# A change to a kernel

A Trainium2 kernel in raw Bass. Each change is traced through the code before it is run; then its result is given, and at the end why.

## The inputs

From the reference program:

~~~python
kernel_name = 'mk_xattn_ffn_d1_seqx_r4_22b2cf'
~~~

The reference program's inputs, by name, type and shape:

~~~text
x: float32 [16, 256, 256]
ctx_1024: float32 [16, 120, 256]
L0_xattn_Wq: float32 [256, 256]
L0_xattn_bq: float32 [256]
L0_xattn_Wk: float32 [256, 256]
L0_xattn_bk: float32 [256]
L0_xattn_Wv: float32 [256, 256]
L0_xattn_bv: float32 [256]
L0_ffn_Wr: float32 [8, 256]
L0_ffn_br: float32 [8]
L0_ffn_W1: float32 [8, 1024, 256]
L0_ffn_b1: float32 [8, 1024]
L0_ffn_W2: float32 [8, 256, 1024]
L0_ffn_b2: float32 [8, 256]
L0_ffn_ln_w: float32 [256]
L0_ffn_ln_b: float32 [256]
~~~

## The kernel

This version passes the check below. Parts that the changes do not touch are left out, as marked.

~~~python
from contextlib import ExitStack
import concourse.bass as bass
from concourse import mybir
F32 = mybir.dt.float32
F16 = mybir.dt.float16
BF16 = mybir.dt.bfloat16
I32 = mybir.dt.int32
U32 = mybir.dt.uint32
ALU = mybir.AluOpType
ACT = mybir.ActivationFunctionType
AX = mybir.AxisListType
P = 128
EPS_LN = 1e-5
EPS_FFN = 1e-12
W_SCALE = 64.0
def at_least(eng, sem, n):
    if not (isinstance(n, int) and n <= 0):
        eng.wait_ge(sem, n)
def alone(eng, sem, n, tally):
    if not (isinstance(n, int) and n <= 0):
        eng.wait_ge(sem, n)
        eng.sem_inc(tally, 1)
def build(nc, x, ctx_in, Wq, bq, Wk, bk, Wv, bv, Wr, br, W1, b1, W2, b2, ln_w, ln_b, out):
    NB, SQ, D = x.shape
    SK = ctx_in.shape[1]
    E, FF, _ = W1.shape
    KD = D // P
    KF = FF // P
    TJ = SQ // P
    NT = NB * TJ
    TOK = NB * SQ
    TOPK = 2
    TB = 2
    BT = TB * P
    BLOCKS = TOPK * TOK // BT + E - 1
    PER_EXPERT = TOK // BT
    TABLE = E * PER_EXPERT + E
    UNITS = TABLE * TB
    SCALE = float(D) ** -0.5
    assert KD == 2 and TJ == 2 and NB == 2 * E and BLOCKS % 2 == 1 and SK <= P
    slot_table = nc.dram_tensor("slot_table", (UNITS * P, 2), I32).ap()
    tokens_dram = nc.dram_tensor("tokens_dram", (TOK, D), F32).ap()
    expert_rows = nc.dram_tensor("expert_rows", (TOPK * TOK + UNITS * P, D), F32).ap()
# ... lines 44 to 47 left out
    w2_v = W2.rearrange("e (k p) f -> p e k f", p=P)
    tok_v = tokens_dram.rearrange("(b j p) d -> p b j d", p=P, j=TJ)
    first_v = expert_rows[0:TOK, :].rearrange("(b j p) d -> p b j d", p=P, j=TJ)
    second_v = expert_rows[TOK:2 * TOK, :].rearrange("(b j p) d -> p b j d", p=P, j=TJ)
    table_v = slot_table.rearrange("(t q) c -> t (q c)", q=P)
    with ExitStack() as stack:
        def sb(name, shape, dt=F32):
            return stack.enter_context(nc.sbuf_tensor(name, shape, dt))
        def sem(name):
            return stack.enter_context(nc.semaphore(name))
        def sem2(name):
            return [sem(f"{name}{i}") for i in range(2)]
        WE = KF * D
# ... lines 61 to 67 left out
        before = sb("before", [P, P], BF16)
# ... lines 69 to 90 left out
        PADS = -(-UNITS // P)
# ... lines 92 to 99 left out
        xn = [sb(f"xn{i}", [P, TJ, D]) for i in range(2)]
        xn2 = [sb(f"xn2_{i}", [P, TJ, D]) for i in range(2)]
        xnt = sb("xnt", [P, KD, SQ])
        work = sb("work", [P, KD * SQ + 2 * KD * SK + 2 * D + 2 * SK + TJ * SK + TJ * P])
        cut = [0]
        def piece(rows, cols):
            cut[0] += cols
            return work[0:rows, cut[0] - cols:cut[0]]
# ... lines 108 to 151 left out
        lnw_bc, lnb_bc = ctx_sb[0], ctx_sb[1]
        xg, y_sb = xn, xn2
        xparts = xnt[:, :, :].rearrange("p k q -> p (k q)").bitcast(F16).rearrange("p (i k q) -> p i k q", i=2, k=KD)
        xhi, xlo = xparts[:, 0, :, :], xparts[:, 1, :, :]
# ... lines 156 to 158 left out
        def by_batch(t):
            return t[:, :].bitcast(F32).rearrange("p (b j d) -> p b j d", b=NB, j=TJ)
# ... lines 161 to 169 left out
        bank = [stack.enter_context(nc.psum_tensor(f"bank{i}", [P, 512], F32)) for i in range(8)]
# ... lines 171 to 183 left out
        HB = len(f_h)
# ... lines 185 to 201 left out
        rn_ready = sem("rn_ready")
        xn2_ready = sem("xn2_ready")
        xn2_stored = sem2("xn2_stored")
        ctxt_mm = sem("ctxt_mm")
        ctxt_ready = sem("ctxt_ready")
# ... lines 207 to 216 left out
        pt_ready = sem("pt_ready")
        o_mm = sem("o_mm")
        x1_ready = sem("x1_ready")
        x2t_mm = sem("x2t_mm")
        xn2t_ready = sem("xn2t_ready")
        lg_mm = sem("lg_mm")
        chosen_ready = sem("chosen_ready")
        rank_mm = sem("rank_mm")
        slots_ready = sem("slots_ready")
        seen_ready = sem("seen_ready")
        rows_copied = sem("rows_copied")
        published = sem2("published")
        w_mm = sem("w_mm")
        whi_ready = sem("whi_ready")
        wlo_ready = sem("wlo_ready")
        count_mm = sem("count_mm")
        blocks_ready = sem("blocks_ready")
        gate_diff = sem("gate_diff")
        gate_exp = sem("gate_exp")
        idx_loaded = sem2("idx_loaded")
        gidx_ready = sem("gidx_ready")
        sidx_ready = sem("sidx_ready")
        b1_staged = sem("b1_staged")
        gathered = sem2("gathered")
        xg_mm = sem("xg_mm")
        xhi_ready = sem("xhi_ready")
        xlo_ready = sem("xlo_ready")
        h_mm = sem("h_mm")
        gelu_ready = sem("gelu_ready")
        hhi_ready = sem("hhi_ready")
        split_ready = sem("split_ready")
        y_mm = sem("y_mm")
        y_ready = sem("y_ready")
        scattered = sem2("scattered")
        rows_loaded = sem2("rows_loaded")
        z_ready = sem("z_ready")
        stats3 = sem("stats3")
        rn3_ready = sem("rn3_ready")
        zn_ready = sem("zn_ready")
        zw_ready = sem("zw_ready")
        o_ready = sem("o_ready")
        stored = sem2("stored")
        norm_self = sem("norm_self")
        tally_dve = sem("tally_dve")
        tally_pool = sem("tally_pool")
        stats_self = sem("stats_self")
        max_self = sem("max_self")
        top_self = sem("top_self")
        slot_self = sem("slot_self")
        z_self = sem("z_self")
        block = stack.enter_context(nc.Block())
        N_SMALL = 6
        PEEL = 8
        GROUPS = 3
        LATE = 4
        ROUTED = 64
        def group_of(t, project, i):
            if project is not None and i < GROUPS:
                m, p = project
                return GROUPS * (2 * m + p) + i, (i + p) % 2, p, p, m, i
            if isinstance(t, int) and NB < t <= NB + LATE:
                r = t - NB - 1
                return GROUPS * NB + 4 * r + i, i % 2, r % 2, r // 2, 4 * (r % 2) + i, GROUPS
            return None
        def steps(eng, step, last):
            def one(m, u):
                back = []
                for d in range(6):
                    t = 2 * m + u
                    inside = not isinstance(t, int) or 0 <= t - d < NB
                    back.append((m - (d + 1 - u) // 2, (u + d) % 2) if inside else None)
                step(2 * m + u, u, *back)
            for t in range(PEEL):
                one(t // 2, t % 2)
            with eng.Fori(PEEL // 2, NB // 2) as m:
                one(m, 0)
                one(m, 1)
            for t in range(NB, NB + last):
                one(t // 2, t % 2)
        @block.sync
        def _(sp):
            def load_rows_in(m, p):
                b = 2 * m + p
                at_least(sp, x_loaded[p], 16 * m)
                sp.dma_start(x1[:, bass.ds(b, 1), :, :].rearrange("p a j d -> p (a j) d"), x_v[:, bass.ds(b, 1), :, :].rearrange("p a j d -> p (a j) d")).then_inc(x_loaded[p], 16)
                at_least(sp, ctxt_mm, b - 1)
                sp.dma_start(ctx_sb[p][0:SK, :], ctx_v[:, bass.ds(b, 1), :].rearrange("p a d -> p (a d)")).then_inc(ctx_loaded[p], 16)
            def load_weights(m, p):
                b = 2 * m + p
                at_least(sp, w_mm, GROUPS * (b - 1))
                if p:
                    dst = stage[1][:, :].rearrange("p (k f) -> p k f", k=KD)[:, :, 0:GROUPS * 2 * P]
                    src = w2_v[:, bass.ds(m, 1), :, 0:GROUPS * 2 * P]
                else:
                    dst = stage[0][:, 0:GROUPS * 2 * D].rearrange("p (c d) -> p c d", d=D)
                    src = w1_v[:, bass.ds(m, 1), 0:GROUPS * 2, :]
                sp.dma_start(dst, src.rearrange("p a c d -> p (a c) d")).then_inc(w_loaded[p], 16)
            def load_late(r):
                sp.wait_ge(w_mm, GROUPS * (NB - 1) if r == 0 else GROUPS * NB + 4 * (r - 1))
                e = slice(4 * (r % 2), 4 * (r % 2) + 4)
                if r < 2:
                    dst = stage[r % 2][:, :].rearrange("p (e c d) -> p e c d", e=4, d=D)
                    src = w1_v[:, e, GROUPS * 2:, :]
                else:
                    dst = stage[r % 2][:, :].rearrange("p (e k f) -> p e k f", e=4, k=KD)
                    src = w2_v[:, e, :, GROUPS * 2 * P:]
                for a in range(4):
                    ins = sp.dma_start(dst[:, a], src[:, a]).then_inc(w_loaded[r % 2], 16)
            for w, src in enumerate((Wq, Wk, Wv)):
                sp.dma_start(wqkv[:, w, :, :], src.rearrange("(k p) d -> p k d", p=P)).then_inc(proj_w_loaded, 16)
            with nc.allow_non_contiguous_dma(reason="two short bias columns"):
                sp.dma_start(bqk[:, 0, :], bq.rearrange("(k p) -> p k", p=P)).then_inc(small_loaded, 16)
                sp.dma_start(bqk[:, 1, :], bk.rearrange("(k p) -> p k", p=P)).then_inc(small_loaded, 16)
            sp.dma_start(wr_in, Wr).then_inc(small_loaded, 16)
            sp.dma_start(b1_in, b1.rearrange("e (c p) -> (e c) p", p=P)).then_inc(small_loaded, 16)
            sp.dma_start(bv_bc[:, :], bv.partition_broadcast(P)).then_inc(small_loaded, 16)
            sp.dma_start(br_bc[:, :], br.partition_broadcast(P)).then_inc(small_loaded, 16)
            load_rows_in(0, 0)
            load_weights(0, 0)
            load_rows_in(0, 1)
            sp.wait_ge(consts_pool, 1)
            for i in range(PADS):
                n = min(P, UNITS - i * P)
                sp.dma_start(table_v[i * P:i * P + n, :], pad_rows[i][0:n].rearrange("p q c -> p (q c)")).then_inc(table_blank, 16)
            load_weights(0, 1)
            def load(t, u, measure, *later):
                m, p = measure
                b = 2 * m + p
                if not (isinstance(b, int) and b < 2):
                    load_rows_in(m, p)
                    load_weights(m, p)
            steps(sp, load, 0)
            for r in range(LATE):
                load_late(r)
            sp.wait_ge(ctxt_mm, NB)
            sp.dma_start(lnb_bc[:, :], ln_b.partition_broadcast(P)).then_inc(shift_loaded, 16)
            for p in range(2):
                sp.wait_ge(published[p], ROUTED * NB // 2)
            sp.wait_ge(blocks_ready, 1)
            def load_rows(m, p):
                j = 2 * m + p
                at_least(sp, idx_loaded[p], 16 * m)
                r = sp.value_load(row[0:1, bass.ds(j, 1)], min_val=0, max_val=TABLE - 1)
                sp.dma_start(idx_all[:, bass.ds(j, 1), :, :].rearrange("p a j c -> p (a j c)"),
                             slot_table[bass.ds(r * BT, BT), :].rearrange("(p j) c -> p (j c)", j=TB)).then_inc(idx_loaded[p], 16)
            for p in range(2):
                load_rows(0, p)
            sp.dma_start(b2_bc, b2.rearrange("e d -> (e d)").partition_broadcast(P)).then_inc(late_loaded, 16)
            sp.dma_start(lnw_bc[:, :], ln_w.partition_broadcast(P)).then_inc(late_loaded, 16)
            with sp.Fori(1, BLOCKS // 2) as m:
                load_rows(m, 0)
                load_rows(m, 1)
            load_rows(BLOCKS // 2, 0)
            sp.wait_ge(h_mm, HB * BLOCKS)
            def load_batch(m, p, dst, src):
                sp.dma_start(dst[:, bass.ds(2 * m + p, 1), :, :].rearrange("p a j d -> p (a j) d"),
                             src[:, bass.ds(2 * m + p, 1), :, :].rearrange("p a j d -> p (a j) d")).then_inc(rows_loaded[p], 16)
            for p in range(2):
                load_batch(0, p, residual, tok_v)
            sp.wait_ge(y_mm, HB * BLOCKS)
            sp.wait_ge(scattered[0], 16 * TB * (BLOCKS // 2 + 1))
            sp.wait_ge(scattered[1], 16 * TB * (BLOCKS // 2))
            def load_three(m, p):
                at_least(sp, rows_loaded[p], 48 * m)
                if not (isinstance(m, int) and m == 0):
                    load_batch(m, p, residual, tok_v)
                load_batch(m, p, first, first_v)
                load_batch(m, p, second, second_v)
            for m in range(2):
                for p in range(2):
                    load_three(m, p)
            with sp.Fori(2, NB // 2) as m:
                for p in range(2):
                    load_three(m, p)
            for p in range(2):
                sp.wait_ge(stored[p], 16 * NB // 2)
        @block.gpsimd
        def _(pool):
            for i in range(PADS):
                nc.gpsimd.iota(pad_rows[i][:, :, 0], [[1, P]], base=0, channel_multiplier=0)
                ins = nc.gpsimd.iota(pad_rows[i][:, :, 1], [[1, P]], base=TOPK * TOK + i * P * P, channel_multiplier=P)
            ins.then_inc(consts_pool, 1)
            nc.gpsimd.memset(ident[:, :], 0.0)
            nc.gpsimd.memset(before[:, :], 1.0)
            nc.gpsimd.memset(ones[:, :], 1.0)
            nc.gpsimd.memset(ones_bf[:, :], 1.0)
            nc.gpsimd.memset(seen[:, :], 0.0)
            nc.gpsimd.memset(minus_half[:, :, :], -0.5).then_inc(pool_self, 1)
            pool.wait_ge(pool_self, 1)
            nc.gpsimd.affine_select(out=ident[:, :], in_=ident[:, :], compare_op=ALU.not_equal, fill=1.0, base=0,
                                    pattern=[[-1, P]], channel_multiplier=1)
            nc.gpsimd.affine_select(out=before[:, :], in_=before[:, :], compare_op=ALU.is_gt, fill=0.0, base=0,
                                    pattern=[[1, P]], channel_multiplier=-1)
            nc.gpsimd.iota(iota8[:, :], [[1, E]], base=0, channel_multiplier=0, allow_small_or_imprecise_dtypes=True)
            nc.gpsimd.iota(slot0[:, :], [[TOK, E]], base=0, channel_multiplier=0, allow_small_or_imprecise_dtypes=True)
            nc.gpsimd.iota(jota[:, :], [[1, BLOCKS]], base=0, channel_multiplier=0, allow_small_or_imprecise_dtypes=True)
            nc.gpsimd.iota(ids[:, :, 0], [[P, NT], [0, TOPK]], base=0, channel_multiplier=1)
            nc.gpsimd.iota(ids[:, :, 1], [[P, NT], [TOK, TOPK]], base=0, channel_multiplier=1).then_inc(consts_pool, 1)
            tick = [1]
            def then_self(ins):
                tick[0] += 1
                ins.then_inc(pool_self, 1)
                pool.wait_ge(pool_self, tick[0])
            def norm(count, mean, var, nmu, ve, half, scale, shift, eps, ready):
                nc.gpsimd.tensor_scalar(nmu, mean, -1.0, None, ALU.mult)
                nc.gpsimd.tensor_scalar(ve, var, eps, None, ALU.add).then_inc(norm_self, 1)
                pool.wait_ge(norm_self, 2 * count + 1)
                nc.gpsimd.tensor_tensor(scale, ve, half, ALU.pow).then_inc(norm_self, 1)
                pool.wait_ge(norm_self, 2 * count + 2)
                nc.gpsimd.tensor_tensor(shift, nmu, scale, ALU.mult).then_inc(ready, 1)
            def step(t, u, measure, project, attend, renorm, route, publish):
                if measure is not None or renorm is not None:
                    w = slice(0 if measure is not None else 1, 2 if renorm is not None else 1)
                    at_least(pool, xn_ready, min(t - 1, NB) if isinstance(t, int) else t - 1)
                    at_least(pool, xn2_ready, t - 4)
                    alone(pool, stats_ready, t + 1, tally_pool)
                    norm(t, mv[u][:, w, :, 0], mv[u][:, w, :, 1], nmu[u][:, w, :], ve[u][:, w, :], minus_half[:, w, :],
                         rn[u][:, w, 0, :], rn[u][:, w, 1, :], EPS_LN, rn_ready)
                if publish is not None:
                    m, p = publish
                    b = 2 * m + p
                    n = TJ * TOPK
                    if isinstance(b, int) and b == 0:
                        pool.wait_ge(table_blank, 16 * PADS)
                    at_least(pool, published[p], ROUTED * m)
                    nc.gpsimd.tensor_copy(rows_now[p][:, :, :], ids[:, bass.ds(b * n, n), :]).then_inc(rows_copied, 1)
                    pool.wait_ge(rows_copied, b + 1)
                    alone(pool, slots_ready, b + 1, tally_pool)
                    for a in range(n):
                        nc.gpsimd.indirect_dma_start(
                            out=slot_table, out_offset=bass.IndirectOffsetOnAxis(ap=slots[p][:, a:a + 1], axis=0),
                            in_=rows_now[p][:, a, :], in_offset=None).then_inc(published[p], 16)
            steps(pool, step, 5)
            def fetch(m, p):
                j = 2 * m + p
                e = pool.value_load(eid[0:1, bass.ds(j, 1)], min_val=0, max_val=E - 1)
                pool.wait_ge(idx_loaded[p], 16 * (m + 1))
                at_least(pool, gathered[p], 16 * TB * m)
                nc.gpsimd.tensor_copy(gidx[p][:, :], idx_all[:, bass.ds(j, 1), :, 0].rearrange("p a j -> p (a j)")).then_inc(gidx_ready, 1)
                pool.wait_ge(gidx_ready, j + 1)
                alone(pool, xg_mm, j - 1, tally_pool)
                for t in range(TB):
                    nc.gpsimd.indirect_dma_start(
                        out=xg[p][:, t, :], out_offset=None, in_=tokens_dram,
                        in_offset=bass.IndirectOffsetOnAxis(ap=gidx[p][:, t:t + 1], axis=0)).then_inc(gathered[p], 16)
                at_least(pool, gelu_ready, HB * (j - 1))
                nc.gpsimd.tensor_copy(b1s[p][:, :], b1t[:, bass.ds(e * KF, KF)]).then_inc(b1_staged, 1)
            def give(m, p):
                j = 2 * m + p
                at_least(pool, scattered[p], 16 * TB * m)
                nc.gpsimd.tensor_copy(sidx[p][:, :], idx_all[:, bass.ds(j, 1), :, 1].rearrange("p a j -> p (a j)")).then_inc(sidx_ready, 1)
                pool.wait_ge(sidx_ready, j + 1)
                alone(pool, y_ready, j + 1, tally_pool)
                for t in range(TB):
                    nc.gpsimd.indirect_dma_start(
                        out=expert_rows, out_offset=bass.IndirectOffsetOnAxis(ap=sidx[p][:, t:t + 1], axis=0),
                        in_=y_sb[p][:, t, :], in_offset=None).then_inc(scattered[p], 16)
            pool.wait_ge(blocks_ready, 1)
            pool.wait_ge(setup_ev, 5)
            for p in range(2):
                pool.wait_ge(xn2_stored[p], 16 * NB // 2)
            for n in range(3):
                fetch(n // 2, n % 2)
# ... lines 480 to 492 left out
            def finish(m, p):
                b = 2 * m + p
                at_least(pool, zn_ready, b - 1)
                alone(pool, rn3_ready, b, tally_pool)
                alone(pool, stats3, b + 1, tally_pool)
                norm(NB + 3 + b, mv3[p][:, :, 0], mv3[p][:, :, 1], nmu[0][:, 0, :], ve[0][:, 0, :], minus_half[:, 0, :],
                     rn3[p][:, 0, :], rn3[p][:, 1, :], EPS_FFN, rn3_ready)
            def add_up(m, p):
                b = 2 * m + p
                pool.wait_ge(zw_ready, b + 1)
                if isinstance(b, int) and b == 0:
                    pool.wait_ge(shift_added, NB)
                at_least(pool, stored[p], 16 * m)
                nc.gpsimd.tensor_tensor(o_sb[p], zw_sb[p], x1[:, bass.ds(b, 1), :, :].rearrange("p a j d -> p (a j) d"),
                                        ALU.add).then_inc(o_ready, 1)
# ... lines 508 to 520 left out
        def _(pe):
# ... lines 522 to 567 left out
            def turned(out, src, count):
                for k in range(KD):
                    for j in range(TJ):
                        ins = nc.tensor.transpose(out[:, k, j * P:(j + 1) * P], src[:, j, k * P:(k + 1) * P], ident[:, :])
                ins.then_inc(count, 1)
            def step(t, u, measure, project, attend, renorm, route, publish):
                if attend is not None:
                    ma, pa = attend
                    a = 2 * ma + pa
                    pe.wait_ge(xnt_ready, a + 1)
# ... lines 578 to 586 left out
                if project is not None:
# ... lines 588 to 593 left out
                    ins.then_inc(ctxt_mm, 1)
                if route is not None:
                    mr, pr = route
                    r = 2 * mr + pr
                    pe.wait_ge(xn2_ready, r + 1)
                    pe.wait_ge(xnt_ready, min(t - 1, NB) if isinstance(t, int) else t - 1)
                    turned(b_x, xn2[pr], x2t_mm)
                transpose_group(t, project, 0)
                if publish is not None:
                    mk, pk = publish
                    pe.wait_ge(chosen_ready, 2 * mk + pk + 1)
                    at_least(pe, seen_ready, 2 * mk + pk)
# ... lines 606 to 621 left out
                if project is not None:
# ... lines 623 to 626 left out
                    ins.then_inc(k_mm, 1)
                if attend is not None:
                    pe.wait_ge(exp_ready, a + 1)
                    for j in range(TJ):
                        ins = nc.tensor.transpose(b_pt[:, j, :], probs[:, j, :], ident[:, :])
                    ins.then_inc(pt_mm, 1)
                transpose_group(t, project, 1)
                if route is not None:
                    pe.wait_ge(xn2t_ready, r + 1)
                    at_least(pe, slot_self, 5 * r - 4)
# ... lines 637 to 640 left out
                    ins.then_inc(lg_mm, 1)
                if attend is not None:
                    pe.wait_ge(pt_ready, a + 1)
                    at_least(pe, x1_ready, a)
# ... lines 645 to 648 left out
                transpose_group(t, project, 3)
            steps(pe, step, 5)
            pe.wait_ge(seen_ready, NB)
            pe.wait_ge(slots_ready, NB)
            nc.tensor.matmul(bank[5][:, 0:E], ones_bf[:, :], seen[:, :], start=True, stop=True).then_inc(count_mm, 1)
            pe.wait_ge(xn2t_ready, NB)
            pe.wait_ge(wlo_ready, GROUPS * NB + 4 * LATE)
            pe.wait_ge(blocks_ready, 1)
            def turn(m, p):
                j = 2 * m + p
                pe.wait_ge(gathered[p], 16 * TB * (m + 1))
                at_least(pe, xlo_ready, j)
                for k in range(KD):
                    for t in range(TB):
                        ins = nc.tensor.transpose(f_x[:, k, t * P:(t + 1) * P], xg[p][:, t, k * P:(k + 1) * P], ident[:, :])
                ins.then_inc(xg_mm, 1)
            def weights_at(m, p):
                return pe.value_load(woff[0:1, bass.ds(2 * m + p, 1)], min_val=0, max_val=(E - 1) * WE)
            def up(m, p, at, after):
                j = 2 * m + p
                pe.wait_ge(xlo_ready, j + 1)
                for c in range(KF):
# ... lines 671 to 674 left out
                    if c == KF - 3:
                        later = weights_at(*after)
                    for k in range(KD):
                        col = bass.ds(at + (c * D + k * P), P)
                        nc.tensor.matmul(dst, w1hi[:, col], xhi[:, k, :], start=(k == 0), stop=False)
                        nc.tensor.matmul(dst, w1hi[:, col], xlo[:, k, :], start=False, stop=False)
                        ins = nc.tensor.matmul(dst, w1lo[:, col], xhi[:, k, :], start=False, stop=(k == KD - 1))
                    if c % 2 == 1:
                        ins.then_inc(h_mm, 1)
                return later
            def down(m, p, at, after=None, turned=None):
                j = 2 * m + p
                later = None
                at_least(pe, y_ready, j)
                for c in range(KF):
                    if c == KF // 2 and turned is not None:
                        turn(*turned)
                    if c % 2 == 0:
                        pe.wait_ge(split_ready, HB * j + c // 2 + 1)
                    if c == KF - 3 and after is not None:
                        later = weights_at(*after)
                    col = bass.ds(at + c * D, D)
                    for t in range(TB):
                        h = slice(c * BT + t * P, c * BT + (t + 1) * P)
                        nc.tensor.matmul(f_y[t], hhi[:, h], w2hi[:, col], start=(c == 0), stop=False)
                        nc.tensor.matmul(f_y[t], hhi[:, h], w2lo[:, col], start=False, stop=False)
                        ins = nc.tensor.matmul(f_y[t], hlo[:, h], w2hi[:, col], start=False, stop=(c == KF - 1))
                    if c % 2 == 1:
                        ins.then_inc(y_mm, 1)
                return later
            def pair(m):
                at = up(m, 1, weights_at(m, 1), (m, 0))
                at = down(m, 0, at, (m + 1, 0), turned=(m + 1, 0))
                at = up(m + 1, 0, at, (m, 1))
                down(m, 1, at, turned=(m + 1, 1))
            LAST = BLOCKS // 2 - 1
            turn(0, 0)
            up(0, 0, weights_at(0, 0), (0, 1))
            turn(0, 1)
            pair(0)
            with pe.Fori(1, LAST) as m:
                pair(m)
            at = up(LAST, 1, weights_at(LAST, 1), (LAST, 0))
            at = down(LAST, 0, at, (LAST + 1, 0), turned=(LAST + 1, 0))
            at = up(LAST + 1, 0, at, (LAST, 1))
            down(LAST, 1, at)
            down(LAST + 1, 0, weights_at(LAST + 1, 0))
        @block.scalar
        def _(act):
            act.wait_ge(setup_mm, 2)
            for c in range(KD):
                nc.scalar.copy(mt[:, c, :], bank[c][:, 0:D])
                ins = nc.scalar.copy(wv_ext[:, c, 0:D], bank[2 + c][:, 0:D])
            ins.then_inc(setup_ev, 1)
            act.wait_ge(setup_mm, 3)
            nc.scalar.copy(wrt[:, :, :], bank[4][:, 0:KD * E].rearrange("p (k e) -> p k e", k=KD))
            nc.scalar.copy(b1t[:, :], bank[4][:, 64:64 + E * KF]).then_inc(setup_ev, 1)
            act.wait_ge(setup_mm, 5)
            nc.scalar.copy(wv_ext[:, :, D], bank[5][:, 0:2])
            nc.scalar.copy(g_col[:, :], bank[5][:, 2:4])
            nc.scalar.copy(c_col[:, :], bank[5][:, 4:5]).then_inc(setup_ev, 1)
            act.wait_ge(setup_ev, 3)
            nc.scalar.activation(ident_c[:, :], ident[:, :], ACT.Identity, scale=c_col[:, 0:1]).then_inc(setup_ev, 2)
            act.wait_ge(setup_ev, 5)
            act.wait_ge(table_blank, 16 * PADS)
            def high_part(t, project, i):
                if group_of(t, project, i) is None:
                    return
                n, w, p, second_w, e, g = group_of(t, project, i)
                act.wait_ge(w_mm, n + 1)
                dst = w2hi if second_w else w1hi
                nc.scalar.activation(dst[:, bass.ds(e * WE + g * 512, 512)], b_w[w], ACT.Copy,
                                     scale=W_SCALE).then_inc(whi_ready, 1)
            def normalised(out, batch, u, which, done):
                for j in range(TJ):
                    ins = nc.scalar.activation(out[:, j, :], x1[:, bass.ds(batch, 1), j, :].rearrange("p a d -> p (a d)"),
                                               ACT.Identity, bias=rn[u][:, which, 1, j:j + 1], scale=rn[u][:, which, 0, j:j + 1])
                ins.then_inc(done, 1)
            def step(t, u, measure, project, attend, renorm, route, publish):
                if project is not None:
                    m, p = project
                    b = 2 * m + p
                    act.wait_ge(ctxt_mm, b + 1)
                    nc.scalar.copy(ctxt[:, :, :], b_ctxt).then_inc(ctxt_ready, 1)
                if route is not None:
                    mr, pr = route
                    r = 2 * mr + pr
                    act.wait_ge(x2t_mm, r + 1)
                    at_least(act, lg_mm, r)
                    nc.scalar.copy(xn2t[:, :, :], b_x).then_inc(xn2t_ready, 1)
                if attend is not None:
                    ma, pa = attend
                    a = 2 * ma + pa
                    act.wait_ge(max_ready, a + 1)
                    for j in range(TJ):
                        ins = nc.scalar.activation(probs[:, j, :], b_s[:, j, :], ACT.Exp, bias=neg[:, j:j + 1],
                                                   scale=SCALE, accum_out=psum_p[:, j:j + 1])
                    ins.then_inc(exp_ready, 1)
                high_part(t, project, 0)
                if project is not None:
                    act.wait_ge(xt_mm, b + 1)
                    nc.scalar.copy(xnt[:, :, :], b_x).then_inc(xnt_ready, 1)
                if project is not None:
                    act.wait_ge(k_mm, b + 1)
                    for c in range(KD):
                        ins = nc.scalar.activation(kt[:, c, :], b_kt[:, c, :], ACT.Identity, bias=g_col[:, c:c + 1])
                    ins.then_inc(kt_ready, 1)
                if attend is not None:
                    act.wait_ge(pt_mm, a + 1)
                    nc.scalar.copy(pt[:, :, :], b_pt).then_inc(pt_ready, 1)
                high_part(t, project, 1)
                if measure is not None:
                    mn, pn = measure
                    act.wait_ge(rn_ready, t + 1)
                    at_least(act, xt_mm, t - 1)
                    normalised(xn[pn], 2 * mn + pn, u, 0, xn_ready)
                high_part(t, project, 2)
                if renorm is not None:
                    ms, ps = renorm
                    n = 2 * ms + ps
                    act.wait_ge(rn_ready, t + 1)
                    at_least(act, x2t_mm, n - 1)
                    at_least(act, xn2_stored[ps], 16 * ms)
                    normalised(xn2[ps], n, u, 1, xn2_ready)
                high_part(t, project, 3)
                if renorm is not None:
                    act.wait_ge(xn2_ready, n + 1)
                    act.dma_start(tok_v[:, bass.ds(n, 1), :, :].rearrange("p a j d -> p (a j) d"), xn2[ps][:, :, :]).then_inc(xn2_stored[ps], 16)
            steps(act, step, 5)
            act.wait_ge(gate_diff, 1)
            nc.scalar.activation(gexp, gexp, ACT.Exp).then_inc(gate_exp, 1)
            nc.scalar.activation(c_col[:, :], c_col[:, :], ACT.Gelu)
            def x_high(m, p):
                j = 2 * m + p
                act.wait_ge(xg_mm, j + 1)
                at_least(act, h_mm, HB * j)
                nc.scalar.copy(xhi, f_x).then_inc(xhi_ready, 1)
            def gelu(m, p, q):
                j = 2 * m + p
                act.wait_ge(h_mm, HB * j + q + 1)
                if q == 0:
                    act.wait_ge(b1_staged, j + 1)
                at_least(act, split_ready, HB * (j - 1) + q + 1)
                for c in (2 * q, 2 * q + 1):
                    ins = nc.scalar.activation(h32[:, c * BT:(c + 1) * BT], f_h[q][:, (c % 2) * BT:(c % 2 + 1) * BT],
                                               ACT.Gelu, bias=b1s[p][:, c:c + 1], scale=1.0 / W_SCALE)
                ins.then_inc(gelu_ready, 1)
            def ahead(m1, p1, m2, p2):
                for q in range(HB):
                    gelu(m1, p1, q)
                x_high(m2, p2)
            x_high(0, 0)
            ahead(0, 0, 0, 1)
            ahead(0, 1, 1, 0)
            ahead(1, 0, 1, 1)
            with act.Fori(1, BLOCKS // 2 - 1) as m:
                ahead(m, 1, m + 1, 0)
                ahead(m + 1, 0, m + 1, 1)
            m = BLOCKS // 2 - 1
            ahead(m, 1, m + 1, 0)
            for q in range(HB):
                gelu(m + 1, 0, q)
            def normal(m, p):
                b = 2 * m + p
                act.wait_ge(rn3_ready, b + 1)
                at_least(act, zw_ready, b - 1)
                for j in range(TJ):
                    ins = nc.scalar.activation(zn_sb[p][:, j, :], z_sb[p][:, j, :], ACT.Identity,
                                               bias=rn3[p][:, 1, j:j + 1], scale=rn3[p][:, 0, j:j + 1])
                ins.then_inc(zn_ready, 1)
            def store(m, p):
                b = 2 * m + p
                act.wait_ge(o_ready, b + 1)
                act.dma_start(out_v[:, bass.ds(b, 1), :, :].rearrange("p a j d -> p (a j) d"), o_sb[p]).then_inc(stored[p], 16)
            normal(0, 0)
            normal(0, 1)
            with act.Fori(1, NB // 2) as m:
                for p in range(2):
                    normal(m, p)
                    store(m - 1, p)
            store(NB // 2 - 1, 0)
            store(NB // 2 - 1, 1)
        @block.vector
        def _(dve):
            tick = [0]
            def chain(ins):
                tick[0] += 1
                ins.then_inc(dve_self, 1)
                dve.wait_ge(dve_self, tick[0])
            dve.wait_ge(small_loaded, 16 * N_SMALL)
            nc.vector.tensor_copy(bq_rep, bqk[:, 0, :].unsqueeze(2).to_broadcast([P, KD, P])).then_inc(bq_spread, 1)
            def low_part(t, project, i):
                if group_of(t, project, i) is None:
                    return
                n, w, p, second_w, e, g = group_of(t, project, i)
                dve.wait_ge(whi_ready, n + 1)
                hi, lo = (w2hi, w2lo) if second_w else (w1hi, w1lo)
                col = bass.ds(e * WE + g * 512, 512)
                nc.vector.scalar_tensor_tensor(out=lo[:, col], in0=b_w[w], scalar=W_SCALE, in1=hi[:, col],
                                               op0=ALU.mult, op1=ALU.subtract).then_inc(wlo_ready, 1)
            def rows_of(batch, j):
                return x1[:, bass.ds(batch, 1), j, :].rearrange("p a d -> p (a d)")
            def step(t, u, measure, project, attend, renorm, route, publish):
                m, p = project or (0, 0)
                ma, pa = attend or (0, 0)
                mr, pr = route or (0, 0)
                mk, pk = publish or (0, 0)
                b, a, r, k = 2 * m + p, 2 * ma + pa, 2 * mr + pr, 2 * mk + pk
                if attend is not None:
                    dve.wait_ge(s_mm, a + 1)
                    nc.vector.tensor_reduce(top[:, :], b_s, AX.X, ALU.max).then_inc(max_self, 1)
                if publish is not None:
                    dve.wait_ge(rank_mm, k + 1)
                    nc.vector.tensor_tensor(slot_e[:, :, :], b_rank, slot0[:, :].unsqueeze(1).to_broadcast([P, TJ, E]), ALU.add).then_inc(slot_self, 1)
                    dve.wait_ge(chosen_ready, k + 1)
                    nc.vector.tensor_tensor(seen[:, :], seen[:, :], chosen[:, 0, :], ALU.add).then_inc(slot_self, 1)
                if attend is not None:
                    dve.wait_ge(max_self, 2 * a + 1)
                    nc.vector.tensor_scalar(neg[:, :], top[:, :], -SCALE, None, ALU.mult).then_inc(max_ready, 1)
                measured = [(w, 2 * z[0] + z[1]) for w, z in enumerate((measure, renorm)) if z is not None]
                if measured:
                    at_least(dve, rn_ready, t - 1)
                    if measure is not None:
                        alone(dve, x_loaded[measure[1]], 16 * (measure[0] + 1), tally_dve)
                    if renorm is not None:
                        alone(dve, x1_ready, t - 2, tally_dve)
                    for w, n in measured:
                        for j in range(TJ):
                            ins = nc.vector.bn_stats(st[u][:, w, j, :], rows_of(n, j))
                    ins.then_inc(stats_self, 1)
                if publish is not None:
                    dve.wait_ge(slot_self, 5 * k + 2)
                    nc.vector.tensor_tensor(seen[:, :], seen[:, :], chosen[:, 1, :], ALU.add).then_inc(seen_ready, 1)
                    for j in range(TJ):
                        ins = nc.vector.tensor_tensor(prod[:, j, :, :], oh[:, j, :, :],
                                                      slot_e[:, j, :].unsqueeze(1).to_broadcast([P, TOPK, E]), ALU.mult)
                        ins.then_inc(slot_self, 1)
                if measured:
                    alone(dve, stats_self, t + 1, tally_dve)
                    for w, n in measured:
                        for j in range(TJ):
                            ins = nc.vector.bn_aggr(mv[u][:, w, j, :], st[u][:, w, j, :])
                    ins.then_inc(stats_ready, 1)
                if publish is not None:
                    dve.wait_ge(slot_self, 5 * k + 4)
                    nc.vector.tensor_reduce(slotf[:, :], prod[:, :, :, :].rearrange("p j k e -> p (j k) e"), AX.X, ALU.add).then_inc(slot_self, 1)
                low_part(t, project, 0)
                if publish is not None:
                    at_least(dve, published[pk], ROUTED * mk)
                    dve.wait_ge(slot_self, 5 * k + 5)
                    nc.vector.tensor_copy(slots[pk][:, :], slotf[:, :]).then_inc(slots_ready, 1)
                if project is not None:
                    dve.wait_ge(v_mm, b + 1)
                    if isinstance(b, int) and b == 0:
                        dve.wait_ge(setup_ev, 5)
                    nc.vector.tensor_tensor(v_sb[p], b_v[:, 0:D], bv_bc[0:SK, :], ALU.add)
                    nc.vector.scalar_tensor_tensor(out=s_diag[p], in0=ident[0:SK, 0:SK], scalar=b_v[:, D:D + 1],
                                                   in1=ident_c[0:SK, 0:SK], op0=ALU.mult, op1=ALU.add).then_inc(v_ready, 1)
                if attend is not None:
                    dve.wait_ge(exp_ready, a + 1)
                    nc.vector.reciprocal(rinv[:, :], psum_p[:, :]).then_inc(max_self, 1)
                if route is not None:
                    dve.wait_ge(lg_mm, r + 1)
                    nc.vector.tensor_tensor(lg[:, :, :], b_lg, br_bc[:, :].unsqueeze(1).to_broadcast([P, TJ, E]), ALU.add).then_inc(top_self, 1)
                low_part(t, project, 1)
                if route is not None:
                    alone(dve, top_self, 5 * r + 1, tally_dve)
                    for j in range(TJ):
                        ins = nc.vector.max(mx[:, j, :], lg[:, j, :])
                    ins.then_inc(top_self, 1)
                if attend is not None:
                    dve.wait_ge(o_mm, a + 1)
                    dve.wait_ge(max_self, 2 * a + 2)
# ... lines 948 to 950 left out
                    ins.then_inc(x1_ready, 1)
                if route is not None:
                    alone(dve, top_self, 5 * r + 2, tally_dve)
                    for j in range(TJ):
# ... lines 955 to 959 left out
                low_part(t, project, 2)
                if route is not None:
                    dve.wait_ge(top_self, 5 * r + 4)
                    nc.vector.tensor_tensor(oh[:, :, :, :].rearrange("p j k e -> p (j k) e"),
                                            iota8[:, :].unsqueeze(1).to_broadcast([P, TJ * TOPK, E]),
                                            ixf[:, :, :].rearrange("p j k -> p (j k)").unsqueeze(2).to_broadcast([P, TJ * TOPK, E]),
                                            ALU.is_equal).then_inc(top_self, 1)
                if route is not None:
                    dve.wait_ge(top_self, 5 * r + 5)
                    nc.vector.tensor_tensor(chosen[:, :, :], oh[:, :, 0, :], oh[:, :, 1, :], ALU.add).then_inc(chosen_ready, 1)
                low_part(t, project, 3)
            steps(dve, step, 5)
            dve.wait_ge(count_mm, 1)
            chain(nc.vector.tensor_scalar(cnt, bank[5][:, 0:E], float(BT - 1), None, ALU.add))
# ... lines 974 to 998 left out
            dve.wait_ge(shift_loaded, 16)
            dve.wait_ge(xn2_ready, NB)
            with dve.Fori(0, NB) as b:
                xb = x1[:, bass.ds(b, 1), :, :].rearrange("p a j d -> p (a j) d")
                nc.vector.tensor_tensor(xb, xb, lnb_bc[:, :].unsqueeze(1).to_broadcast([P, TJ, D]), ALU.add).then_inc(shift_added, 1)
            def x_low(m, p):
                j = 2 * m + p
                dve.wait_ge(xhi_ready, j + 1)
                nc.vector.tensor_tensor(xlo, f_x, xhi, ALU.subtract).then_inc(xlo_ready, 1)
            def split(m, p, parts=range(HB)):
                j = 2 * m + p
                for q in parts:
                    s = slice(q * 2 * BT, (q + 1) * 2 * BT)
                    dve.wait_ge(gelu_ready, HB * j + q + 1)
                    at_least(dve, y_mm, HB * (j - 1) + q + 1)
                    nc.vector.tensor_copy(hhi[:, s], h32[:, s]).then_inc(hhi_ready, 1)
                    dve.wait_ge(hhi_ready, HB * j + q + 1)
                    nc.vector.tensor_tensor(hlo[:, s], h32[:, s], hhi[:, s], ALU.subtract).then_inc(split_ready, 1)
            def y_out(m, p):
                j = 2 * m + p
                e = dve.value_load(eid[0:1, bass.ds(j, 1)], min_val=0, max_val=E - 1)
                dve.wait_ge(y_mm, HB * (j + 1))
                at_least(dve, scattered[p], 16 * TB * m)
                for t in range(TB):
                    ins = nc.vector.scalar_tensor_tensor(out=y_sb[p][:, t, :], in0=f_y[t], scalar=1.0 / W_SCALE,
                                                         in1=b2_bc[:, bass.ds(e * D, D)], op0=ALU.mult, op1=ALU.add)
                ins.then_inc(y_ready, 1)
            def ahead(m1, p1, m2, p2):
                split(m1, p1, range(HB // 2))
                x_low(m2, p2)
                split(m1, p1, range(HB // 2, HB))
            x_low(0, 0)
            x_low(0, 1)
            split(0, 0)
            ahead(0, 1, 1, 0)
            dve.wait_ge(late_loaded, 32)
            y_out(0, 0)
            ahead(1, 0, 1, 1)
            y_out(0, 1)
            with dve.Fori(1, BLOCKS // 2 - 1) as m:
                ahead(m, 1, m + 1, 0)
                y_out(m, 0)
                ahead(m + 1, 0, m + 1, 1)
                y_out(m, 1)
            m = BLOCKS // 2 - 1
            ahead(m, 1, m + 1, 0)
            y_out(m, 0)
            split(m + 1, 0)
# ... lines 1047 to 1065 left out
            def measure_z(m, p):
                alone(dve, z_ready, 2 * m + p + 1, tally_dve)
                for j in range(TJ):
                    ins = nc.vector.bn_aggr(mv3[p][:, j, :], st3[p][:, j, :])
                ins.then_inc(stats3, 1)
            def affine(m, p):
                b = 2 * m + p
                dve.wait_ge(zn_ready, b + 1)
                at_least(dve, o_ready, b - 1)
                nc.vector.tensor_tensor(zw_sb[p], zn_sb[p], lnw_bc[:, :].unsqueeze(1).to_broadcast([P, TJ, D]),
                                        ALU.mult).then_inc(zw_ready, 1)
# ... lines 1077 to 1093 left out
_INS = ['x', 'ctx_1024', 'L0_xattn_Wq', 'L0_xattn_bq', 'L0_xattn_Wk', 'L0_xattn_bk', 'L0_xattn_Wv', 'L0_xattn_bv',
        'L0_ffn_Wr', 'L0_ffn_br', 'L0_ffn_W1', 'L0_ffn_b1', 'L0_ffn_W2', 'L0_ffn_b2', 'L0_ffn_ln_w', 'L0_ffn_ln_b']
_OUTS = [((16, 256, 256), 'float32')]
def kernel(**inputs):
# ... lines 1098 to 1103 left out
    for name in _INS:
        a = _np.ascontiguousarray(inputs[name])
        arrays[f"in_{name}_dram"] = a
        args.append(nc.dram_tensor(f"in_{name}_dram", a.shape, _mybir.dt.from_np(a.dtype), kind="ExternalInput").ap())
    for i, (shape, dtype) in enumerate(_OUTS):
        dt = _mybir.dt.from_np(_np.dtype(dtype))
        args.append(nc.dram_tensor(f"out_{i}_dram", shape, dt, kind="ExternalOutput").ap())
# ... lines 1111 to 1115 left out
~~~

## The check

Each version is built for the chip and then run in the instruction-level simulator with its race detector on. The run must end, and the outputs must be finite and agree with the reference within bounds. A version can fail by a data race, a semaphore race, a deadlock, NaN or inf, wrong values, a read of memory that it has not written, or a refusal by the build. The simulator fills memory that was never written with NaN and refuses most reads of bytes that still belong to an earlier tile. The race detector takes semaphore waits and drains, with what follows from them, as order. Queue order serves between TensorE's matmuls and transposes, except in the row-tile case below; on another engine it does not order a compute instruction's write after an earlier compute instruction's read, whatever the distance. It also counts as data races, when nothing orders them, two engines on one PSUM bank and 32-partition quadrant, reads included; two matmuls from different row tiles of one tiling mode into one bank and quadrant; and two Pool instructions in which different Q7 cores both read or both write the same 16 partitions, the cores being counted from each operand's start partition. A wait on an engine's compute instruction covers its earlier compute instructions. Most reads of SBUF or PSUM bytes last written under another tensor's name are refused, padding included.

## Change 1, to the kernel above

~~~diff
--- before.py
+++ after.py
@@ -339,13 +339,18 @@
                 n = min(P, UNITS - i * P)
                 sp.dma_start(table_v[i * P:i * P + n, :], pad_rows[i][0:n].rearrange("p q c -> p (q c)")).then_inc(table_blank, 16)
             load_weights(0, 1)
-            def load(t, u, measure, *later):
-                m, p = measure
-                b = 2 * m + p
-                if not (isinstance(b, int) and b < 2):
-                    load_rows_in(m, p)
-                    load_weights(m, p)
-            steps(sp, load, 0)
+            def step(t, u, measure, project, attend, renorm, route, publish):
+                ahead = measure is not None and not (isinstance(t, int) and t < 2)
+                if ahead:
+                    load_rows_in(*measure)
+                if route is not None:
+                    mr, pr = route
+                    r = 2 * mr + pr
+                    sp.wait_ge(xn2_ready, r + 1)
+                    sp.dma_start(tok_v[:, bass.ds(r, 1), :, :].rearrange("p a j d -> p (a j) d"), xn2[pr][:, :, :]).then_inc(xn2_stored[pr], 16)
+                if ahead:
+                    load_weights(*measure)
+            steps(sp, step, 4)
             for r in range(LATE):
                 load_late(r)
             sp.wait_ge(ctxt_mm, NB)
@@ -797,9 +802,6 @@
                     at_least(act, xn2_stored[ps], 16 * ms)
                     normalised(xn2[ps], n, u, 1, xn2_ready)
                 high_part(t, project, 3)
-                if renorm is not None:
-                    act.wait_ge(xn2_ready, n + 1)
-                    act.dma_start(tok_v[:, bass.ds(n, 1), :, :].rearrange("p a j d -> p (a j) d"), xn2[ps][:, :, :]).then_inc(xn2_stored[ps], 16)
             steps(act, step, 5)
             act.wait_ge(gate_diff, 1)
             nc.scalar.activation(gexp, gexp, ACT.Exp).then_inc(gate_exp, 1)
~~~

### Trace

1. Inventory of the diff.
 - Hunk 1 (sync): `load`, run by `steps(sp, load, 0)`, becomes `step`, run by `steps(sp, step, 4)`. It keeps `load_rows_in` (`x1`, `ctx_sb`, `x_loaded`, `ctx_loaded`) and `load_weights` (`stage`, `w_loaded`). Between them it adds a wait on `xn2_ready` and a DMA from `xn2[pr]` to `tok_v` that increments `xn2_stored[pr]`.
 - Hunk 2 (scalar): removes `act.wait_ge(xn2_ready, n + 1)` and the same DMA from the end of each ACT step.

2. Constants. The output shape is (16, 256, 256), so NB = 16, D = 256 and TJ = 2. `assert NB == 2 * E` gives E = 8. `GROUPS * NB` is 48 and LATE is 4. `back` holds batches t-0 to t-5: measure t, project t-1, attend t-2, renorm t-3, route t-4, publish t-5.

3. Number of stores. Route needs 0 <= t-4 < 16, so t = 4 to 19. `steps(sp, step, 4)` runs t = 0..7 peeled, 8..15 in the Fori, then 16..19. That makes 16 stores, eight per parity, so each `xn2_stored[p]` ends at 128 = `16 * NB // 2`, which is what Pool waits for. The count is right.

4. Are the loads unchanged? `ahead` is true for t = 2..15. For t >= 16, measure is None. Batches 0 and 1 are still loaded before `steps`. In the Fori t is an expression, so `isinstance` is false and `ahead` is true. The set of loads is the same.

5. Does the moved store read finished data? SP waits `xn2_ready >= r + 1`. ACT attaches that increment to the last activation of batch r in `normalised`, and a wait on it covers that engine's earlier instruction too. The read of `xn2[pr]` is ordered after the write.

6. Does the overwrite of `xn2[ps]` still wait for the store? ACT keeps `at_least(act, xn2_stored[ps], 16 * ms)`. For n = 2 that is 16 on parity 0, the store of batch 0. For n = 14 it is 112, which is seven stores. Could a later store fill this count? Store n is issued only after `xn2_ready >= n + 1`, which ACT reaches only after `16 * ms` has been met. One store per parity is in flight, so the Trainium skill's DMA page warning about two DMAs sharing one semaphore is not met.

7. Is the operand legal? A plain float32 copy from SBUF to DRAM from the SP queue involves no cast and no accumulate. The access patterns are those ACT used, with 128 partitions in dim 0.

8. First trips on SP. At t = 4 it loads rows of batch 4 (`ctxt_mm >= 3`, from PE step 3), waits `xn2_ready >= 1` (ACT step 3, renorm n = 0), stores, then waits `w_mm >= 9` for the weights of batch 4. Does ACT step 3 need anything SP has not issued? Its high parts are for project batch 2, whose weights were issued at SP step 2. Its measured rows are batch 3, issued at SP step 3. No cycle appears here.

9. Middle trip, t = 10. SP waits `xn2_ready >= 7`, produced at ACT step 9 with n = 6. ACT step 9 uses the groups of project batch 8, loaded at SP step 8, and `xn2_stored[0] >= 48`, that is stores 0, 2 and 4, of which batch 4 was stored at SP step 8. All of that precedes SP step 10.

10. Tail on SP. At t = 16 the wait is `xn2_ready >= 13` (ACT step 15). At t = 17 it is 14, from ACT step 16, where `group_of(16, project 15, i)` uses the weights of batch 15, loaded at SP step 15. At t = 18, r = 14 and the wait is `xn2_ready >= 15`. At t = 19 it is 16. Only after all four does SP reach `for r in range(LATE): load_late(r)`. Earlier, `steps(sp, load, 0)` ended at t = 15 and `load_late(0)` followed directly.

11. Who produces `xn2_ready` = 15? ACT at step 17, renorm n = 14. Inside that step the order is `high_part(t, project, 0)`, `high_part(t, project, 1)`, the measure part (absent), `high_part(t, project, 2)`, then the renorm block. At t = 17 project would be batch 16, so it is None, and `NB < t <= NB + LATE` holds. `group_of` gives r = 0, n = 48 + i, second_w = 0, group index GROUPS. ACT therefore runs `act.wait_ge(w_mm, 49)`, then 50 and 51, before it can normalise batch 14.

12. Who brings `w_mm` to 49? PE in `transpose_group(17, None, 0)`, whose body is left out. Its source is late group 0, the W1 chunks from `GROUPS * 2` onward for four experts. The printed code brings these into `stage[0]` only in `load_late(0)`. The previous load into `stage[0]` held `w1_v[:, m, 0:GROUPS * 2, :]` for batch 14, which is different data. In the kernel that passes, PE must therefore be held until `load_late(0)` lands, and `w_loaded[0]` is the semaphore that DMA increments. Batches 0..14 of parity 0 bring `w_loaded[0]` to 128, and the four DMAs of `load_late(0)` bring it to 192. The exact wait line is not printed, but the late group cannot be ordered after its data without one.

13. Could `load_late(0)` be issued in any other way? It sits in the SP program after `steps(sp, step, 4)`, and no other engine loads `stage`. SP executes its waits in program order, so the wait at t = 18 blocks it.

14. The cycle closes. SP at t = 18 waits for `xn2_ready >= 15`. ACT at step 17 waits for `w_mm >= 49` before making it. PE at step 17 waits for the late weights. Those weights are issued by SP after t = 19. No alternative producer exists for any of the three, so this does not depend on timing.

15. Was the removed ACT block free of this? There the store followed `high_part(t, project, 3)` on ACT, and SP had already passed on to `load_late`. The SP wait on `w_mm >= 45` for r = 0 is met by PE step 15. The new SP waits are what put an ACT result ahead of the late loads.

16. Does anything fail earlier? Steps 5 to 9 show the stores ordered on both sides through t = 17, and `tokens_dram` is read only after both `xn2_stored` waits. No race or unwritten read arises before the stall. The forecast is a hang in the pipeline tail: SP at t = 18, ACT at step 17 and PE at its first late weight group. The only reservation is the unseen body of `transpose_group`.

Verdict before the run: it deadlocks (chance of passing: 3 in 100).

### Result

The version deadlocked.

~~~text
DeadlockException: Deadlock detected!
simulate(): machine quiescent with 16 timeline(s) still parked — deadlock:
  Core 0: DVE waits for PE, PE waits for SP, SP waits for ACT, ACT waits for DVE.
  The program has branches, so an instruction said to be still to come may never run.
  Core 0: DVE is stuck at I-5967 (TensorTensor, kernel.py:890): rank_mm (Sem143) is 12 and
~~~

## Trying a fix

Step 14 found this cycle. DVE's `rank_mm` wait of 12 against 13 is publish k = 12 at t = 17, behind PE's first late group; ACT waits for DVE's `max_ready`. SP waits for ACT before `load_late(0)`. The message is cut after "and".

~~~diff
--- before.py
+++ after.py
@@ -351,7 +351,7 @@
                 if ahead:
                     load_weights(*measure)
+                if isinstance(t, int) and t >= NB:
+                    load_late(t - NB)
             steps(sp, step, 4)
-            for r in range(LATE):
-                load_late(r)
             sp.wait_ge(ctxt_mm, NB)
             sp.dma_start(lnb_bc[:, :], ln_b.partition_broadcast(P)).then_inc(shift_loaded, 16)
~~~

`load_late(0)` to `load_late(3)` now follow the stores of t = 16 to 19. The t = 18 store needs ACT step 17 and late group 0, already issued; t = 19 needs group 1. The late waits, 45, 48, 52 and 56 on `w_mm`, need only PE steps 15 to 18. Order and counts of weight loads stay unchanged. The left-out PE wait lines and a fault hidden behind the stall are the remaining risk, judged small. Chance of passing: 93 in 100.

The patched version passed the check.

The pass confirms that the cycle is gone and that no second fault hid behind it; the patched version was not run on a chip. The patch cures the fault and keeps every store on SP. It gives up some freedom: each late load now stands behind a store's `xn2_ready` wait, 13 for `load_late(0)`. Placing the call before `if route is not None:` would only take away the wait of the same step: `load_late(0)` would still stand behind the wait of 12 at t = 15. The cause's "behind PE's first late group" rests on the left-out `transpose_group`.

## Why change 1 failed

The rule comes from the code: each engine meets its waits in program order, so a load must not stand behind a wait whose result needs that load. Before the change the stores sat on ACT, and SP reached `load_late(0)` after t = 15 with only its `w_mm` wait ahead. A chip would hang too; the Trainium skill's page on debugging hangs names unsatisfiable semaphore waits as a cause. Not run on a chip.

The trace in hindsight. The forecast of a deadlock was right. Steps 10, 12 and 13 decided it: late loads behind SP's t = 18 wait, and PE needing them at step 17.

Step 11 is false in "Inside that step the order is `high_part(t, project, 0)`": the route and attend blocks come first, and ACT meets its `max_ready` wait before any `w_mm` wait. Step 14's "ACT at step 17 waits for `w_mm >= 49`" names a wait that ACT does not reach, since DVE holds back `max_ready`. The trace thus missed DVE, and the try's "Step 14 found this cycle" says too much, since the reported cycle runs through DVE. The trace's shorter cycle through `w_mm` would also close.

Step 12 inferred PE's wait from the left-out `transpose_group`; the message's "PE waits for SP" settles that dependence but not the exact semaphore. The pass of the patched version, which only moves the late loads, agrees with it.

To carry over. When a store with its wait moves onto a queue that also issues loads, run the pipeline's tail and list which loads now sit behind the new wait, and whether the awaited result needs them through any other engine. Follow each engine's waits in printed order to name the one it really stops at.
